# A change to a kernel

A Trainium2 kernel in Tile. Each change is traced through the code before it is run; then its result is given, and at the end why.

## The inputs

From the reference program:

~~~python
kernel_name = 'mk_metaformer_d2_conv_nchw256_5c52e0'
~~~

The reference program's inputs, by name, type and shape:

~~~text
x: float32 [4, 256, 32, 32]
L0_conv_qkv_w: float32 [512, 256]
L0_conv_qkv_b: float32 [512]
L0_conv_proj_w: float32 [256, 256]
L0_conv_proj_b: float32 [256]
L0_conv_pe_w: float32 [256, 1, 3, 3]
L0_conv_pe_b: float32 [256]
L0_conv_g1_w: float32 [128, 256]
L0_conv_g1_b: float32 [128]
L0_conv_g2_w: float32 [1, 128]
L0_conv_g2_b: float32 [1]
L0_ffn_router_w: float32 [8, 256]
L0_ffn_w1: float32 [8, 256, 256]
L0_ffn_b1: float32 [8, 256]
L0_ffn_w2: float32 [8, 256, 256]
L0_ffn_b2: float32 [8, 256]
L1_conv_A_log: float32 [256, 16]
L1_conv_D: float32 [256]
L1_conv_W_delta: float32 [256, 256]
L1_conv_b_delta: float32 [256]
L1_conv_W_B: float32 [256, 16]
L1_conv_W_C: float32 [256, 16]
L1_ffn_Wr: float32 [256, 8]
L1_ffn_br: float32 [8]
L1_ffn_ln_g: float32 [8, 256]
L1_ffn_ln_b: float32 [8, 256]
L1_ffn_W1: float32 [8, 256, 1024]
L1_ffn_b1: float32 [8, 1024]
L1_ffn_W2: float32 [8, 1024, 256]
L1_ffn_b2: float32 [8, 256]
~~~

## The kernel

This version passes the check below. Parts that the changes do not touch are left out, as marked.

~~~python
import math
from contextlib import ExitStack
import concourse.bass as bass
import concourse.tile as tile
from concourse import mybir
from concourse.bass import ts
from concourse.masks import make_identity
from concourse._compat import with_exitstack
F32 = mybir.dt.float32
F16 = mybir.dt.float16
BF16 = mybir.dt.bfloat16
I32 = mybir.dt.int32
AF = mybir.ActivationFunctionType
ALU = mybir.AluOpType
AX = mybir.AxisListType
PSUM = bass.MemoryType.PSUM
P = 128
B = 4
C = 256
CT = C // P
HW = 32
L = HW * HW
NT = L // P
NTA = B * NT
HALF = 512
NHALF = L // HALF
NH = 8
KD = 16
HD = 32
E = 8
HID = 1024
# ... lines 32 to 37 stand in the diff
WIN = 7
WIDE = 256.0
BIG = 2.0 ** 14
@with_exitstack
def metaformer(ctx: ExitStack, tc: tile.TileContext, t: dict, out: bass.AP):
    nc = tc.nc
    cons = ctx.enter_context(tc.tile_pool(name="cons", bufs=1))
    ident = cons.tile([P, P], F32, tag="ident", name="ident")
    make_identity(nc, ident)
    mean_w = cons.tile([P, P], F32, tag="mean_w", name="mean_w")
    nc.vector.memset(mean_w, 1.0 / C)
    ones_row = cons.tile([1, P], F32, tag="ones_row", name="ones_row")
    nc.vector.memset(ones_row, 1.0)
    first = cons.tile([P, E], F32, tag="first", name="first")
    nc.gpsimd.iota(first, [[-1, E]], base=E, channel_multiplier=0,
                   allow_small_or_imprecise_dtypes=True)
    x = [cons.tile([P, CT, L], F32, tag=f"x{b}", name=f"x{b}") for b in range(B)]
    def image(b):
        return t["x"][b].rearrange("(c p) n -> p c n", p=P)
    def load(pool, name, shape, src=None, eng=None):
        w = pool.tile(shape, F32, tag=name, name=name)
        (eng or nc.scalar).dma_start(w, t[name] if src is None else src)
        return w
    def load_rows(pool, name, cols):
        return load(pool, name, [P, CT, cols], t[name].rearrange("(c p) o -> p c o", p=P))
    def layer_norm(dst, src, eps, pool, psum, tag):
        sq = pool.tile([P, CT, L], F32, tag="ln_sq", name="ln_sq")
        for h in range(NHALF):
            cols = ts(h, HALF)
            mean = psum.tile([P, HALF], F32, tag=tag, name="ln_mean")
            for c in range(CT):
                nc.tensor.matmul(mean, mean_w, src[:, c, cols], start=(c == 0), stop=(c == CT - 1))
            for c in range(CT):
                nc.vector.tensor_tensor(dst[:, c, cols], src[:, c, cols], mean, ALU.subtract)
                nc.scalar.activation(sq[:, c, cols], dst[:, c, cols], AF.Square)
        var = psum.tile([P, NT], F32, tag=tag, name="ln_var")
        for n in range(NT):
            for c in range(CT):
                nc.tensor.matmul(var[:, n : n + 1], sq[:, c, ts(n, P)], mean_w[:, 0:1],
                                 start=(c == 0), stop=(c == CT - 1))
        ve = pool.tile([P, NT], F32, tag="ln_ve", name="ln_ve")
        nc.vector.tensor_scalar(ve, var, eps, None, ALU.add)
        sd = pool.tile([P, NT], F32, tag="ln_sd", name="ln_sd")
        nc.scalar.activation(sd, ve, AF.Sqrt)
        r0 = pool.tile([P, NT], F32, tag="ln_r0", name="ln_r0")
        nc.vector.reciprocal(r0, sd)
        rr = pool.tile([P, NT], F32, tag="ln_rr", name="ln_rr")
        nc.vector.tensor_tensor(rr, r0, r0, ALU.mult)
        nc.vector.tensor_tensor(rr, rr, ve, ALU.mult)
        nc.vector.tensor_scalar(rr, rr, -0.5, 1.5, ALU.mult, ALU.add)
        rs = pool.tile([P, NT], F32, tag="ln_rs", name="ln_rs")
        nc.vector.tensor_tensor(rs, r0, rr, ALU.mult)
        for h in range(NHALF):
            rb = psum.tile([P, HALF], F32, tag=tag, name="ln_rb")
            for i in range(HALF // P):
                n = h * (HALF // P) + i
                nc.tensor.matmul(rb[:, ts(i, P)], rs[:, n : n + 1].to_broadcast([P, P]), ident,
# ... lines 95 to 101 stand in the diff
            return pool.tile([P, NTA], F32, tag=name, name=name)
        def wide(a):
            return a.unsqueeze(2).to_broadcast([P, NTA, E])
        prob, red = t3("tk_prob"), t2("tk_red")
        nc.vector.tensor_reduce(red, lg, AX.X, ALU.max)
        nc.vector.tensor_tensor(prob, lg, wide(red), ALU.subtract)
        nc.scalar.activation(prob, prob, AF.Exp)
# ... lines 109 to 115 stand in the diff
            nc.vector.tensor_tensor(score, src, wide(value), ALU.is_equal)
            nc.vector.tensor_tensor(score, score, order, ALU.mult)
            nc.vector.tensor_reduce(red, score, AX.X, ALU.max)
            nc.vector.tensor_tensor(onehot, score, wide(red), ALU.is_equal)
        m1, m2, hot1, hot2 = t2("tk_m1"), t2("tk_m2"), t3("tk_hot1"), t3("tk_hot2")
        best(prob, m1, hot1)
        nc.vector.scalar_tensor_tensor(rest, hot1, -2.0, prob, ALU.mult, ALU.add)
        best(rest, m2, hot2)
        tot = t2("tk_tot")
# ... lines 125 to 130 stand in the diff
        return comb
    def start_acc(acc, comb, b2, pool, psum, tag):
        for g in range(NTA // 4):
            ct_ps = psum.tile([E, 4, P], F32, tag=tag, name="ct_ps")
            for i in range(4):
                nc.tensor.transpose(ct_ps[:, i, :], comb[:, g * 4 + i, :], ident)
            ct = pool.tile([E, 4, P], F32, tag="ct", name="ct")
            nc.scalar.copy(ct, ct_ps)
            for i in range(4):
                y0 = psum.tile([P, C], F32, tag=tag, name="y0")
                nc.tensor.matmul(y0, ct[:, i, :], b2, start=True, stop=True)
                nc.scalar.copy(acc[:, g * 4 + i, :], y0)
    kf = cons.tile([P, 1], F32, tag="kf", name="kf")
    okc = cons.tile([P, 2 * B * NP, R], F32, tag="okc", name="okc")
    with ExitStack() as st:
        wp = st.enter_context(tc.tile_pool(name="a_w", bufs=1))
        wqk = load_rows(wp, "wqk", 4 * P)
        wv = load_rows(wp, "wv", C)
        wproj = load_rows(wp, "wproj", C)
        g1 = load_rows(wp, "g1", P)
        bqk = load(wp, "bqk", [P, 4])
        bv_row = load(wp, "bv_row", [1, C])
        bv_col = load(wp, "bv_col", [P, CT])
        bproj = load(wp, "bproj", [P, CT])
        pe_w = load(wp, "pe_w", [P, CT, 9])
        pe_b = load(wp, "pe_b", [P, CT])
        g1b = load(wp, "g1b", [P, 1])
        g2 = load(wp, "g2", [P, 1])
        g2b = load(wp, "g2b", [P, 1])
        diag = wp.tile([P, CT, 9, P], F32, tag="diag", name="diag")
        for c in range(CT):
            for k in range(9):
                nc.gpsimd.tensor_scalar(diag[:, c, k, :], ident, pe_w[:, c, k : k + 1], None, ALU.mult)
        nc.vector.tensor_scalar(bqk[:, 0:2], bqk[:, 0:2], QS, None, ALU.mult)
        drop = wp.tile([P, P], BF16, tag="drop", name="drop")
        nc.vector.tensor_scalar(drop, ident, -BIG * QS, None, ALU.mult)
# ... lines 167 to 174 left out
        ones = wp.tile([P, HD], F32, tag="ones", name="ones")
        nc.vector.memset(ones, 1.0)
# ... lines 177 to 180 left out
        nc.gpsimd.iota(idx, [[1, WIN + 1]], base=0, channel_multiplier=0,
                       allow_small_or_imprecise_dtypes=True)
        xn = x
        gsum = wp.tile([P, B * NHALF], F32, tag="gsum", name="gsum")
        with tc.tile_pool(name="a_ln", bufs=2) as lp, \
                tc.tile_pool(name="a_lnp", bufs=4, space=PSUM) as psl:
            for b in range(B):
                x_in = lp.tile([P, CT, L], F32, tag="x_in", name="x_in")
                nc.sync.dma_start(x_in, image(b))
                layer_norm(xn[b], x_in, 1e-6, lp, psl, "m")
                for h in range(NHALF):
                    gp = psl.tile([P, HALF], F32, tag="m", name="gp")
# ... lines 193 to 195 left out
                    gr = lp.tile([P, HALF], F32, tag="gr", name="gr")
                    nc.scalar.activation(gr, gp, AF.Relu, bias=g1b)
                    gq = psl.tile([P, HALF], F32, tag="m", name="gq")
                    nc.tensor.matmul(gq, g2.to_broadcast([P, P]), gr, start=True, stop=True)
                    gs = lp.tile([P, HALF], F32, tag="gs", name="gs")
                    i = b * NHALF + h
                    nc.scalar.activation(gs, gq, AF.Sigmoid, bias=g2b, accum_out=gsum[:, i : i + 1])
        def col(name, dt=F32):
            return wp.tile([P, 1], dt, tag=name, name=name)
        nc.vector.tensor_reduce(kf, gsum, AX.X, ALU.add)
        nc.vector.tensor_scalar(kf, kf, 1.0 / B, None, ALU.mult)
        ki, keep, over = col("ki", I32), col("keep"), col("over")
        nc.vector.tensor_copy(ki, kf)
        nc.vector.tensor_copy(keep, ki)
# ... lines 210 to 243 left out
        ends = wp.tile([P, 2, NP, R], F32, tag="ends", name="ends")
# ... lines 245 to 248 left out
        ps1 = st.enter_context(tc.tile_pool(name="a_ps1", bufs=1, space=PSUM))
        wk = st.enter_context(tc.tile_pool(name="a_work", bufs=1))
        p2 = st.enter_context(tc.tile_pool(name="a_p2", bufs=2))
# ... lines 252 to 256 left out
        class Image:
            def __init__(self, b):
# ... lines 259 to 261 left out
                for c in range(CT):
# ... lines 263 to 267 left out
                    nc.scalar.activation(self.vpad[:, c, 1 : HW + 1, 1 : HW + 1],
                                         vp.rearrange("p (r w) -> p r w", w=HW), AF.Identity,
                                         bias=bv_col[:, c : c + 1])
# ... lines 271 to 304 left out
        class Group:
            def __init__(self, b, g):
# ... lines 307 to 319 left out
                tp = wide_ps("ktp")
# ... lines 321 to 344 left out
                sd = p2.tile([P, NP, R], F32, tag="sd", name="sd")
# ... lines 346 to 350 left out
            def begin(self):
                mo, sd = self.mo, self.sd
                self.small = p2.tile([P, NP, R], F32, tag="small", name="small")
                nc.vector.tensor_scalar(self.small, mo[:, 1], 100.0 * QS * QS, None, ALU.is_le)
                br = p2.tile([P, NP, 2, 2, R], F32, tag="br", name="br")
# ... lines 356 to 363 left out
        class Batch:
# ... lines 365 to 371 left out
            def count(self, i, r):
                thr, u = self.cur[:, 0, r : r + 1], self.cur[:, 1, r : r + 1]
                if on_dve(i, r):
                    junk = p2.tile([P, L], BF16, tag="junk_v", name="junk_v", bufs=1)
                    nc.vector.tensor_scalar(junk, self.row(r), thr, None, ALU.is_lt, ALU.add, accum_out=u)
                else:
                    junk = p2.tile([P, L], BF16, tag="junk_a", name="junk_a", bufs=1)
# ... lines 379 to 398 left out
                pick = p2.tile([P, 2, R], I32, tag="pick", name="pick")
# ... lines 400 to 536 left out
    def attention_by_bits(st):
        wp = st.enter_context(tc.tile_pool(name="a_w", bufs=1))
        ps_s = st.enter_context(tc.tile_pool(name="a_ps_s", bufs=2, space=PSUM))
        ps1 = st.enter_context(tc.tile_pool(name="a_ps1", bufs=2, space=PSUM))
# ... lines 541 to 559 left out
        dram = st.enter_context(tc.tile_pool(name="b_dram", bufs=1, space=bass.MemoryType.DRAM))
# ... lines 561 to 564 left out
        p2 = st.enter_context(tc.tile_pool(name="a_p2", bufs=2))
        with tc.For_i(0, B, 1) as b:
# ... lines 567 to 587 left out
            for g in range(2):
# ... lines 589 to 597 left out
                for j in range(4):
# ... lines 599 to 614 left out
                    junk = p2.tile([P, L], F16, tag="junk", name="junk", bufs=1)
                    for n in range(NT):
                        nc.vector.tensor_scalar(junk, s[n], 0.0, None, ALU.is_ge, ALU.add,
                                                accum_out=cnt[:, n : n + 1])
# ... lines 619 to 621 left out
                    for bit in range(30, -1, -1):
                        nc.vector.scalar_tensor_tensor(cand, key, 1 << bit, flip,
                                                       ALU.bitwise_or, ALU.bitwise_xor)
                        for n in range(NT):
                            nc.vector.tensor_scalar(junk, s[n], candf[:, n : n + 1], None, ALU.is_ge, ALU.add,
                                                    accum_out=cnt[:, n : n + 1])
# ... lines 628 to 636 left out
                    for n in range(NT):
                        one = slice(n, n + 1)
# ... lines 639 to 642 left out
                        nc.vector.tensor_scalar(junk, s[n], kthf[:, one], None, ALU.is_gt, ALU.add,
                                                accum_out=gt[:, one])
# ... lines 645 to 650 left out
                        nc.vector.scalar_tensor_tensor(pr, pr, 1.0, rank, ALU.mult, ALU.mult,
                                                       accum_out=den[:, one])
                        pT = p2.tile([P, NT, P], F32, tag="pT", name="pT")
                        for h in range(NHALF):
                            tp = ps1.tile([P, 4, P], F32, tag="tp", name="tp")
# ... lines 656 to 666 left out
            for c in range(CT):
                for h in range(NHALF):
# ... lines 669 to 674 left out
                    for i in range(4):
                        nc.tensor.matmul(ap_[:, ts(i, P)], oT[:, h * 4 + i, ts(c, P)], ident,
                                         start=False, stop=(i == 3))
                    nc.scalar.activation(a[:, c, ts(h, HALF)], ap_, AF.Identity, bias=pe_b[:, c : c + 1])
            for c in range(CT):
                for h in range(NHALF):
# ... lines 681 to 684 left out
                    xs = xb[:, c, ts(h, HALF)]
                    nc.vector.scalar_tensor_tensor(xs, pp, bproj[:, c : c + 1], xs, ALU.add, ALU.add)
            nc.sync.dma_start(x_out[bass.ds(b, 1)].rearrange("o (c p) n -> p (o c) n", p=P), xb)
        for i in range(B):
            nc.sync.dma_start(x[i], x_out[i].rearrange("(c p) n -> p c n", p=P))
    bad = cons.tile([1, 1], I32, tag="bad", name="bad")
    with tc.tile_pool(name="g_ps", bufs=1, space=PSUM) as pool_p, tc.tile_pool(name="g_sb", bufs=1) as pool_s:
        fine = pool_s.tile([P, 1], F32, tag="fine", name="fine")
        nc.vector.tensor_reduce(fine, okc, AX.XY, ALU.min)
        tot = pool_p.tile([P, 1], F32, tag="tot", name="tot")
        nc.tensor.matmul(tot, mean_w, fine, start=True, stop=True)
        nc.vector.tensor_scalar(bad, tot[0:1], (P - 0.5) / C, None, ALU.is_lt)
    again = nc.values_load(bad[0:1, 0:1], min_val=0, max_val=1,
                           skip_runtime_bounds_check_because="a comparison gives 0 or 1")
    with tc.If(again > 0), ExitStack() as st:
        attention_by_bits(st)
    with ExitStack() as st:
        wp = st.enter_context(tc.tile_pool(name="m0_w", bufs=1))
        p2 = st.enter_context(tc.tile_pool(name="m0_p2", bufs=2))
        psl = st.enter_context(tc.tile_pool(name="m0_psl", bufs=1, space=PSUM))
        ps2 = st.enter_context(tc.tile_pool(name="m0_ps2", bufs=2, space=PSUM))
        ps3 = st.enter_context(tc.tile_pool(name="m0_ps3", bufs=3, space=PSUM))
        rw = load_rows(wp, "rw0", E)
        b1 = load(wp, "b1_0", [P, E, CT])
        b2 = load(wp, "b2_0", [E, C])
        w1 = wp.tile([P, E, CT, C], F32, tag="w1", name="w1")
        w2 = wp.tile([P, E, CT, C], F32, tag="w2", name="w2")
        for e in range(E):
            nc.sync.dma_start(w1[:, e], t["w1_0"][e].rearrange("(c p) f -> p c f", p=P))
            nc.sync.dma_start(w2[:, e], t["w2_0"][e].rearrange("(c p) f -> p c f", p=P))
        tn = [wp.tile([P, CT, L], F32, tag=f"tn{b}", name=f"tn{b}") for b in range(B)]
        lg = psl.tile([P, NTA, E], F32, tag="lg", name="lg")
        for b in range(B):
            layer_norm(tn[b], x[b], 1e-5, p2, ps2, "m")
            nc.gpsimd.tensor_tensor(x[b], x[b], tn[b], ALU.add)
            for n in range(NT):
                for c in range(CT):
                    nc.tensor.matmul(lg[:, b * NT + n, :], tn[b][:, c, ts(n, P)], rw[:, c, :],
                                     start=(c == 0), stop=(c == CT - 1))
        comb = top2(lg, wp)
        acc = wp.tile([P, NTA, C], F32, tag="acc", name="acc")
        start_acc(acc, comb, b2, p2, ps2, "m")
        for e in range(E):
            for b in range(B):
                for h in range(NHALF):
                    hid = p2.tile([P, CT, HALF], F32, tag="hid", name="hid", bufs=3)
                    for f in range(CT):
                        hp = ps3.tile([P, HALF], F32, tag="hp", name="hp")
                        for c in range(CT):
                            nc.tensor.matmul(hp, w1[:, e, c, ts(f, P)], tn[b][:, c, ts(h, HALF)],
                                             start=(c == 0), stop=(c == CT - 1))
                        nc.scalar.activation(hid[:, f, :], hp, AF.Gelu, bias=b1[:, e, f : f + 1])
                    for i in range(4):
                        n = b * NT + h * 4 + i
                        y = ps2.tile([P, C], F32, tag="y", name="y")
                        for f in range(CT):
                            nc.tensor.matmul(y, hid[:, f, ts(i, P)], w2[:, e, f, :],
                                             start=(f == 0), stop=(f == CT - 1))
                        nc.vector.scalar_tensor_tensor(acc[:, n, :], y, comb[:, n, e : e + 1], acc[:, n, :],
                                                       ALU.mult, ALU.add)
        for b in range(B):
            for c in range(CT):
                for h in range(NHALF):
                    tp = ps2.tile([P, 4, P], F32, tag="m", name="tp")
                    for i in range(4):
                        nc.tensor.transpose(tp[:, i, :], acc[:, b * NT + h * 4 + i, ts(c, P)], ident)
                    xs = x[b][:, c, ts(h, HALF)]
                    nc.vector.tensor_tensor(xs, tp.rearrange("p a b -> p (a b)"), xs, ALU.add)
    with ExitStack() as st:
        wp = st.enter_context(tc.tile_pool(name="s_w", bufs=1))
        p1 = st.enter_context(tc.tile_pool(name="s_p1", bufs=1))
        p2 = st.enter_context(tc.tile_pool(name="s_p2", bufs=2))
        dram = st.enter_context(tc.tile_pool(name="s_dram", bufs=2, space=bass.MemoryType.DRAM))
        ps_m = st.enter_context(tc.tile_pool(name="s_ps_m", bufs=2, space=PSUM))
        ps_h = st.enter_context(tc.tile_pool(name="s_ps_h", bufs=2, space=PSUM))
        ps_y = st.enter_context(tc.tile_pool(name="s_ps_y", bufs=1, space=PSUM))
        wd = load_rows(wp, "wd", C)
        wbc = load_rows(wp, "wbc", 2 * NS)
        bd = load(wp, "bd", [P, CT])
        dsk = load(wp, "dskip", [P, CT])
        am = load(wp, "a_log", [P, CT, NS])
        nc.scalar.activation(am, am, AF.Exp)
        nc.vector.tensor_scalar(am, am, -1.0, None, ALU.mult)
        def rows_flipped(a):
            return a.rearrange("p (r w) -> p r w", w=HW)[:, ::-1, :]
        def cols_flipped(a):
            return a.rearrange("p (r w) -> p w r", w=HW)[:, ::-1, :]
        def grid(a):
            return a.rearrange("p (r w) -> p r w", w=HW)
        class Prep:
            def __init__(self, b):
                self.b = b
                self.delta = p2.tile([P, CT, L], F32, tag="delta", name="delta")
                self.dx = p2.tile([P, CT, L], F32, tag="dx", name="dx")
                self.bc = dram.tile([2 * NS, L], F32, tag="bc_d", name="bc_d")
            def steps(self):
# ... lines 781 to 783 left out
                for h in range(NHALF):
                    cols = ts(h, HALF)
                    mean = ps_m.tile([P, HALF], F32, tag="m", name="ln_mean")
                    for c in range(CT):
                        nc.tensor.matmul(mean, mean_w, x[b][:, c, cols], start=(c == 0), stop=(c == CT - 1))
                    yield
                    for c in range(CT):
                        nc.vector.tensor_tensor(xm[:, c, cols], x[b][:, c, cols], mean, ALU.subtract)
                        nc.scalar.activation(sq[:, c, cols], xm[:, c, cols], AF.Square)
                yield
                var = ps_m.tile([P, NT], F32, tag="m", name="ln_var")
                for n in range(NT):
                    for c in range(CT):
                        nc.tensor.matmul(var[:, n : n + 1], sq[:, c, ts(n, P)], mean_w[:, 0:1],
                                         start=(c == 0), stop=(c == CT - 1))
                yield
                ve, sd, r0, rr, rs = (p1.tile([P, NT], F32, tag=f"ln_{i}", name=f"ln_{i}")
                                      for i in ("ve", "sd", "r0", "rr", "rs"))
                nc.vector.tensor_scalar(ve, var, 1e-6, None, ALU.add)
                nc.scalar.activation(sd, ve, AF.Sqrt)
                yield
                nc.vector.reciprocal(r0, sd)
                nc.vector.tensor_tensor(rr, r0, r0, ALU.mult)
                nc.vector.tensor_tensor(rr, rr, ve, ALU.mult)
                nc.vector.tensor_scalar(rr, rr, -0.5, 1.5, ALU.mult, ALU.add)
                nc.vector.tensor_tensor(rs, r0, rr, ALU.mult)
                for h in range(NHALF):
                    rb = ps_m.tile([P, HALF], F32, tag="m", name="ln_rb")
                    for i in range(HALF // P):
                        n = h * (HALF // P) + i
                        nc.tensor.matmul(rb[:, ts(i, P)], rs[:, n : n + 1].to_broadcast([P, P]), ident,
# ... lines 815 to 820 left out
                for h in range(NHALF):
# ... lines 822 to 825 left out
                    nc.scalar.copy(bc[:, ts(h, HALF)], bp)
                nc.sync.dma_start(self.bc, bc)
                yield
                for c in range(CT):
                    for h in range(NHALF):
                        cols = ts(h, HALF)
# ... lines 832 to 851 left out
                        nc.vector.scalar_tensor_tensor(x[b][:, c, cols], xm[:, c, cols], dsk[:, c : c + 1],
                                                       x[b][:, c, cols], ALU.mult, ALU.add)
                    yield
        class Scan:
# ... lines 856 to 862 left out
            def inputs(self):
# ... lines 864 to 873 left out
                nc.scalar.copy(grid(self.u_r), rows_flipped(self.u))
                nc.scalar.copy(grid(self.u_c), cols_flipped(self.u))
            def direction(self, i):
# ... lines 877 to 888 left out
                if i == 0:
                    self.hp = ps_h.tile([P, L], F32, tag="hp", name="hp")
                for h in range(NHALF):
                    nc.tensor.matmul(self.hp[:, ts(h, HALF)], ident, view[:, ts(h, HW // NHALF), :],
                                     start=(i == 0), stop=(i == 3))
            def output(self, y):
                yc = p2.tile([P, L], F32, tag="yc", name="yc")
                nc.vector.tensor_tensor(yc, self.hp, self.cb, ALU.mult)
                for h in range(NHALF):
                    nc.tensor.matmul(y[:, ts(h, HALF)], ident, yc[:, ts(h, HALF)],
                                     start=(self.s == 0), stop=(self.s == NS - 1))
                if self.s == NS - 1:
                    xs = x[self.b][:, self.c]
                    nc.vector.scalar_tensor_tensor(xs, y, 0.25, xs, ALU.mult, ALU.add)
        preps = [Prep(0)]
        for _ in preps[0].steps():
            pass
        order = [(b, c, s) for b in range(B) for c in range(CT) for s in range(NS)]
        scans, steps, y, ys = [], iter(()), None, []
        AHEAD = 2
        for i in range(len(order) + AHEAD):
            if i < len(order):
                b, c, s = order[i]
                scans.append(Scan(preps[b], c, s))
                scans[i].rows()
            k = i - 1
            if 0 <= k < len(order):
                scans[k].inputs()
            k = i - 2
            if k < 0:
                continue
            b, c, s = order[k]
            if c == 0 and s == 0 and b + 1 < B:
                preps.append(Prep(b + 1))
                steps = preps[-1].steps()
            ys.append(ps_y.tile([P, L], F32, tag="y", name="y") if s == 0 else ys[-1])
            scans[k].direction(0)
            if k > 0:
                scans[k - 1].output(ys[k - 1])
            for d in (1, 2, 3):
                scans[k].direction(d)
            next(steps, None)
# ... lines 931 to 996 stand in the diff
    f = np.float32
    a = {}
    def cols(v):
        v = v.reshape(*v.shape[:-1], -1, P)
        return np.moveaxis(v, -1, 0)
    a["x"] = i["x"].reshape(B, C, L)
    w = i["L0_conv_qkv_w"].reshape(NH, 2 * KD + HD, C)
    bias = i["L0_conv_qkv_b"].reshape(NH, 2 * KD + HD)
    wqk = np.zeros((C, 2, NH, 32), f)
    bqk = np.zeros((2, NH, 32), f)
    for k in range(2):
        wqk[:, k, :, :KD] = w[:, k * KD : (k + 1) * KD].transpose(2, 0, 1)
        bqk[k, :, :KD] = bias[:, k * KD : (k + 1) * KD]
    a["wqk"] = wqk.reshape(C, 4 * P)
    a["bqk"] = cols(bqk.reshape(4 * P))
    a["wv"] = w[:, 2 * KD :].reshape(C, C).T
    a["bv_row"] = bias[:, 2 * KD :].reshape(1, C)
    a["bv_col"] = cols(bias[:, 2 * KD :].reshape(C))
    a["wproj"] = i["L0_conv_proj_w"].T
    a["bproj"] = cols(i["L0_conv_proj_b"])
    a["pe_w"] = i["L0_conv_pe_w"].reshape(CT, P, 9).transpose(1, 0, 2)
    a["pe_b"] = cols(i["L0_conv_pe_b"])
    a["g1"] = i["L0_conv_g1_w"].T
    a["g1b"] = i["L0_conv_g1_b"].reshape(P, 1)
    a["g2"] = i["L0_conv_g2_w"].reshape(P, 1)
    a["g2b"] = np.repeat(i["L0_conv_g2_b"].reshape(1, 1), P, axis=0)
    a["rw0"] = i["L0_ffn_router_w"].T
    a["w1_0"] = i["L0_ffn_w1"]
    a["b1_0"] = cols(i["L0_ffn_b1"])
# ... lines 1026 to 1028 left out
    a["dskip"] = cols(i["L1_conv_D"])
    a["wd"] = i["L1_conv_W_delta"]
    a["bd"] = cols(i["L1_conv_b_delta"])
    a["wbc"] = np.concatenate([i["L1_conv_W_B"], i["L1_conv_W_C"]], axis=1)
    a["wr1"] = i["L1_ffn_Wr"]
    a["br1"] = i["L1_ffn_br"].reshape(1, E)
    a["ln_g1"] = cols(i["L1_ffn_ln_g"])
    a["ln_b1"] = cols(i["L1_ffn_ln_b"])
    a["w1_1"] = i["L1_ffn_W1"]
    a["b1_1"] = cols(i["L1_ffn_b1"])
    a["w2_1"] = i["L1_ffn_W2"]
    a["b2_1"] = i["L1_ffn_b2"]
    return {k: np.ascontiguousarray(v) for k, v in a.items()}
def kernel(**inputs):
# ... lines 1043 to 1046 left out
    for name, v in _layout(inputs).items():
        arrays[f"in_{name}"] = v
        args[name] = nc.dram_tensor(f"in_{name}", v.shape, mybir.dt.from_np(v.dtype), kind="ExternalInput").ap()
    out = nc.dram_tensor("out_0", (B, C, L), F32, kind="ExternalOutput").ap()
# ... lines 1051 to 1053 left out
    return r.results[0]["out_0"].reshape(B, C, HW, HW)
~~~

## The check

Each version is built for the chip and then run in the instruction-level simulator with its race detector on. The run must end, and the outputs must be finite and agree with the reference within bounds. A version can fail by a data race, a semaphore race, a deadlock, NaN or inf, wrong values, a read of memory that it has not written, or a refusal by the build. The simulator fills memory that was never written with NaN and refuses most reads of bytes that still belong to an earlier tile. Tile gives a tile its slot at its first write; tiles of one tag take their slots in the order in which the code first writes them, while other ready work may be reordered; a deadlock over slots is found when the kernel is built. The race detector takes semaphore waits and drains, with what follows from them, as order. Queue order serves between TensorE's matmuls and transposes, except in the row-tile case below; on another engine it does not order a compute instruction's write after an earlier compute instruction's read, whatever the distance. It also counts as data races, when nothing orders them, two engines on one PSUM bank and 32-partition quadrant, reads included; two matmuls from different row tiles of one tiling mode into one bank and quadrant; and two Pool instructions in which different Q7 cores both read or both write the same 16 partitions, the cores being counted from each operand's start partition. A wait on an engine's compute instruction covers its earlier compute instructions. Most reads of SBUF or PSUM bytes last written under another tensor's name are refused, padding included.

## Change 1, to the kernel above

~~~diff
--- before.py
+++ after.py
@@ -32,6 +32,8 @@
 NF = HID // P
 NS = 16
 SCALE = KD ** -0.5
+T = 256
+NTILE = 2 * B * L // T + E - 1
 NP = NT // 2
 R = 8
 QS = 2.0 ** -10
@@ -95,7 +97,7 @@
                                  start=True, stop=True)
             for c in range(CT):
                 nc.vector.tensor_tensor(dst[:, c, ts(h, HALF)], dst[:, c, ts(h, HALF)], rb, ALU.mult)
-    def top2(lg, pool):
+    def top2(lg, pool, hots=None, wts=None, keep=None):
         def t3(name):
             return pool.tile([P, NTA, E], F32, tag=name, name=name)
         def t2(name):
@@ -109,7 +111,8 @@
         nc.vector.tensor_reduce(red, prob, AX.X, ALU.add)
         nc.vector.reciprocal(red, red)
         nc.vector.tensor_tensor(prob, prob, wide(red), ALU.mult)
-        score, rest, comb = t3("tk_score"), t3("tk_rest"), t3("tk_comb")
+        score, rest = t3("tk_score"), t3("tk_rest")
+        comb = (keep or pool).tile([P, NTA, E], F32, tag="tk_comb", name="tk_comb")
         order = first.unsqueeze(1).to_broadcast([P, NTA, E])
         def best(src, value, onehot):
             nc.vector.tensor_reduce(value, src, AX.X, ALU.max)
@@ -125,6 +128,10 @@
         nc.vector.tensor_tensor(tot, m1, m2, ALU.add)
         nc.vector.tensor_scalar(tot, tot, 1e-12, None, ALU.max)
         nc.vector.reciprocal(tot, tot)
+        if hots is not None:
+            hots += [hot1, hot2]
+            for k, m in enumerate((m1, m2)):
+                nc.vector.tensor_tensor(wts[:, k], m, tot, ALU.mult)
         nc.vector.tensor_tensor(comb, hot1, hot2, ALU.add)
         nc.vector.tensor_tensor(comb, comb, prob, ALU.mult)
         nc.vector.tensor_tensor(comb, comb, wide(tot), ALU.mult)
@@ -931,66 +938,210 @@
         scans[-1].output(ys[-1])
     with ExitStack() as st:
         wp = st.enter_context(tc.tile_pool(name="m1_w", bufs=1))
-        p2 = st.enter_context(tc.tile_pool(name="m1_p2", bufs=2))
-        psl = st.enter_context(tc.tile_pool(name="m1_psl", bufs=1, space=PSUM))
-        ps2 = st.enter_context(tc.tile_pool(name="m1_ps2", bufs=2, space=PSUM))
-        ps3 = st.enter_context(tc.tile_pool(name="m1_ps3", bufs=3, space=PSUM))
+        dram = st.enter_context(tc.tile_pool(name="m1_dram", bufs=1, space=bass.MemoryType.DRAM))
+        slots_x = dram.tile([NTILE * T, C], F32, tag="slots_x", name="slots_x")
+        slots_y = dram.tile([NTILE * T, C], F32, tag="slots_y", name="slots_y")
         rw = load_rows(wp, "wr1", E)
         br = load(wp, "br1", [1, E])
-        lng = load(wp, "ln_g1", [P, E, CT])
-        lnb = load(wp, "ln_b1", [P, E, CT])
-        b1 = load(wp, "b1_1", [P, E, NF])
         b2 = load(wp, "b2_1", [E, C])
-        tn = [wp.tile([P, CT, L], F32, tag=f"tn{b}", name=f"tn{b}") for b in range(B)]
-        lg = psl.tile([P, NTA, E], F32, tag="lg", name="lg")
-        with tc.tile_pool(name="m1_ln", bufs=1) as lp:
+        w2 = wp.tile([P, E, NF, C], F32, tag="w2", name="w2")
+        for e in range(E):
+            nc.sync.dma_start(w2[:, e], t["w2_1"][e].rearrange("(f p) d -> p f d", p=P))
+        def small(name, shape, dt=F32):
+            return wp.tile([P, *shape], dt, tag=name, name=name)
+        lg = small("lg", [NTA, E])
+        slot = small("slot", [2, NTA], I32)
+        wts = small("wts", [2, NTA])
+        which = wp.tile([1, NTILE], I32, tag="which", name="which")
+        with ExitStack() as sa:
+            pa = sa.enter_context(tc.tile_pool(name="m1_a", bufs=1))
+            psa = sa.enter_context(tc.tile_pool(name="m1_psa", bufs=3, space=PSUM))
+            psl = sa.enter_context(tc.tile_pool(name="m1_psl", bufs=1, space=PSUM))
+            def tmp(name, shape, dt=F32):
+                return pa.tile([P, *shape], dt, tag=name, name=name)
+            before = tmp("before", [P])
+            nc.gpsimd.memset(before, 1.0)
+            nc.gpsimd.affine_select(out=before, in_=before, pattern=[[1, P]], compare_op=ALU.is_gt,
+                                    fill=0.0, base=0, channel_multiplier=-1)
+            ones = tmp("ones", [P])
+            nc.vector.memset(ones, 1.0)
+            br_ps = psl.tile([P, E], F32, tag="lg", name="br_ps")
+            nc.tensor.matmul(br_ps, ones_row, br, start=True, stop=True)
+            brs = tmp("brs", [E])
+            nc.vector.tensor_copy(brs, br_ps)
+            tok = tmp("tok", [NTA, C])
+            var = tmp("var", [NTA])
+            lg_ps = psl.tile([P, NTA, E], F32, tag="lg", name="lg_ps")
             for b in range(B):
-                xt = lp.tile([P, CT, L], F32, tag="xt", name="xt", bufs=2)
-                layer_norm(xt, x[b], 1e-5, lp, ps2, "m")
-                for n in range(NT):
+                d = pa.tile([P, CT, L], F32, tag="d", name="d", bufs=2)
+                for h in range(NHALF):
+                    cols = ts(h, HALF)
+                    mean = psa.tile([P, HALF], F32, tag="m", name="mean")
                     for c in range(CT):
-                        nc.tensor.matmul(lg[:, b * NT + n, :], xt[:, c, ts(n, P)], rw[:, c, :],
-                                         start=(c == 0), stop=False)
-                    nc.tensor.matmul(lg[:, b * NT + n, :], ones_row, br, start=False, stop=True)
-                layer_norm(tn[b], xt, 1e-5, lp, ps2, "m")
-        comb = top2(lg, wp)
-        acc = wp.tile([P, NTA, C], F32, tag="acc", name="acc")
-        start_acc(acc, comb, b2, p2, ps2, "m")
-        for e in range(E):
-            w1 = p2.tile([P, CT, HID], F32, tag="w1", name="w1")
-            nc.sync.dma_start(w1, t["w1_1"][e].rearrange("(c p) f -> p c f", p=P))
-            w2 = p2.tile([P, NF, C], F32, tag="w2", name="w2")
-            nc.sync.dma_start(w2, t["w2_1"][e].rearrange("(f p) d -> p f d", p=P))
+                        nc.tensor.matmul(mean, mean_w, x[b][:, c, cols], start=(c == 0), stop=(c == CT - 1))
+                    for c in range(CT):
+                        nc.vector.tensor_tensor(d[:, c, cols], x[b][:, c, cols], mean, ALU.subtract)
+                for a in range(NT // 2):
+                    tp = psa.tile([P, 2, C], F32, tag="t", name="tp")
+                    for i in range(2):
+                        for c in range(CT):
+                            nc.tensor.transpose(tp[:, i, ts(c, P)], d[:, c, ts(a * 2 + i, P)], ident)
+                    n = b * NT + a * 2
+                    nc.vector.tensor_copy(tok[:, n : n + 2], tp)
+                    for i in range(2):
+                        junk = pa.tile([P, C], BF16, tag="junk", name="junk", bufs=2)
+                        nc.scalar.activation(junk, tp[:, i], AF.Square, accum_out=var[:, n + i : n + i + 1])
+                    for i in range(2):
+                        for c in range(CT):
+                            nc.tensor.matmul(lg_ps[:, n + i, :], d[:, c, ts(a * 2 + i, P)], rw[:, c, :],
+                                             start=(c == 0), stop=(c == CT - 1))
+            def rsqrt(dst, v):
+                sd, r0 = tmp("rs_sd", [NTA]), tmp("rs_r0", [NTA])
+                nc.scalar.activation(sd, v, AF.Sqrt)
+                nc.vector.reciprocal(r0, sd)
+                nc.vector.tensor_tensor(sd, r0, r0, ALU.mult)
+                nc.vector.tensor_tensor(sd, sd, v, ALU.mult)
+                nc.vector.tensor_scalar(sd, sd, -0.5, 1.5, ALU.mult, ALU.add)
+                nc.vector.tensor_tensor(dst, r0, sd, ALU.mult)
+            ve, s1, s2 = tmp("ve", [NTA]), tmp("s1", [NTA]), tmp("s2", [NTA])
+            nc.vector.tensor_scalar(var, var, 1.0 / C, None, ALU.mult)
+            nc.vector.tensor_scalar(ve, var, 1e-5, None, ALU.add)
+            rsqrt(s1, ve)
+            nc.vector.tensor_tensor(ve, s1, s1, ALU.mult)
+            nc.vector.tensor_tensor(ve, ve, var, ALU.mult)
+            nc.vector.tensor_scalar(ve, ve, 1e-5, None, ALU.add)
+            rsqrt(s2, ve)
+            nc.vector.tensor_tensor(s2, s2, s1, ALU.mult)
+            nc.vector.tensor_tensor(lg, lg_ps, s1.unsqueeze(2).to_broadcast([P, NTA, E]), ALU.mult)
+            nc.vector.tensor_tensor(lg, lg, brs.unsqueeze(1).to_broadcast([P, NTA, E]), ALU.add)
+            for n in range(NTA):
+                nc.vector.tensor_scalar(tok[:, n], tok[:, n], s2[:, n : n + 1], None, ALU.mult)
+            comb = top2(lg, pa, hots := [], wts, wp)
+            both = tmp("both", [NTA, E])
+            nc.vector.tensor_tensor(both, hots[0], hots[1], ALU.add)
+            flat = both.rearrange("p n e -> p (n e)")
+            pre = psa.tile([P, NTA, E], F32, tag="m", name="pre")
+            nc.tensor.matmul(pre.rearrange("p n e -> p (n e)"), before, flat, start=True, stop=True)
+            tot = psa.tile([P, NTA, E], F32, tag="m", name="tot")
+            nc.tensor.matmul(tot.rearrange("p n e -> p (n e)"), ones, flat, start=True, stop=True)
+            tote = tmp("tote", [E, NTA])
+            nc.vector.tensor_copy(tote, tot.rearrange("p n e -> p e n"))
+            keep = tmp("keep", [E, NTA])
+            nc.vector.memset(keep, 1.0)
+            nc.vector.memset(keep[:, :, 0:1], 0.0)
+            cum = tmp("cum", [E, NTA])
+            nc.vector.tensor_tensor_scan(cum.rearrange("p e n -> p (e n)"), keep.rearrange("p e n -> p (e n)"),
+                                         tote.rearrange("p e n -> p (e n)"), 0.0, ALU.mult, ALU.add)
+            steps = tmp("steps", [NTA * P // T])
+            nc.gpsimd.iota(steps, [[T, NTA * P // T]], base=0, channel_multiplier=0,
+                           allow_small_or_imprecise_dtypes=True)
+            more = tmp("more", [E, NTA * P // T])
+            nc.vector.tensor_tensor(more, cum[:, :, NTA - 1 : NTA].to_broadcast([P, E, NTA * P // T]),
+                                    steps.unsqueeze(1).to_broadcast([P, E, NTA * P // T]), ALU.is_gt)
+            tiles, ends, firsts, one = tmp("tiles", [E]), tmp("ends", [E]), tmp("firsts", [E]), tmp("one", [E])
+            nc.vector.tensor_reduce(tiles, more, AX.X, ALU.add)
+            nc.vector.memset(one, 1.0)
+            nc.vector.tensor_tensor_scan(ends, one, tiles, 0.0, ALU.mult, ALU.add)
+            nc.vector.tensor_tensor(firsts, ends, tiles, ALU.subtract)
+            nc.vector.tensor_scalar(firsts, firsts, float(T), None, ALU.mult)
+            place = tmp("place", [E, NTA])
+            nc.vector.tensor_tensor(place, cum, tote, ALU.subtract)
+            nc.vector.tensor_tensor(place, place, firsts.unsqueeze(2).to_broadcast([P, E, NTA]), ALU.add)
+            nc.vector.tensor_tensor(place, place, pre.rearrange("p n e -> p e n"), ALU.add)
+            pick = tmp("pick", [NTA, E])
+            slotf = tmp("slotf", [NTA])
+            for k in range(2):
+                nc.vector.tensor_tensor(pick, hots[k], place.rearrange("p e n -> p n e"), ALU.mult)
+                nc.vector.tensor_reduce(slotf, pick, AX.X, ALU.add)
+                nc.vector.tensor_copy(slot[:, k], slotf)
+            ids = tmp("ids", [NTILE])
+            nc.gpsimd.iota(ids, [[1, NTILE]], base=0, channel_multiplier=0, allow_small_or_imprecise_dtypes=True)
+            past = tmp("past", [NTILE, E])
+            nc.vector.tensor_tensor(past, ids.unsqueeze(2).to_broadcast([P, NTILE, E]),
+                                    ends.unsqueeze(1).to_broadcast([P, NTILE, E]), ALU.is_ge)
+            expert = tmp("expert", [NTILE])
+            nc.vector.tensor_reduce(expert, past, AX.X, ALU.add)
+            nc.vector.tensor_scalar(expert, expert, float(E - 1), None, ALU.min)
+            nc.vector.tensor_copy(which, expert[0:1])
+            for n in range(NTA):
+                for k in range(2):
+                    nc.gpsimd.indirect_dma_start(
+                        out=slots_x, out_offset=bass.IndirectOffsetOnAxis(ap=slot[:, k, n : n + 1], axis=0),
+                        in_=tok[:, n], in_offset=None)
+        with ExitStack() as sb:
+            pb = sb.enter_context(tc.tile_pool(name="m1_b", bufs=2))
+            ps_t = sb.enter_context(tc.tile_pool(name="m1_ps_t", bufs=2, space=PSUM))
+            ps_h = sb.enter_context(tc.tile_pool(name="m1_ps_h", bufs=3, space=PSUM))
+            ps_y = sb.enter_context(tc.tile_pool(name="m1_ps_y", bufs=2, space=PSUM))
+            for i in range(NTILE):
+                e = nc.values_load(which[0:1, i : i + 1], engines=[mybir.EngineType.SP, mybir.EngineType.DVE],
+                                   min_val=0, max_val=E - 1,
+                                   skip_runtime_bounds_check_because="the minimum with E - 1 of a count")
+                w1 = pb.tile([P, CT, HID], F32, tag="w1", name="w1")
+                nc.sync.dma_start(w1, t["w1_1"][bass.ds(e, 1)].rearrange("o (c p) f -> p (o c) f", p=P))
+                lng = pb.tile([P, CT], F32, tag="lng", name="lng")
+                nc.sync.dma_start(lng, t["ln_g1"][:, bass.ds(e, 1)].rearrange("p o c -> p (o c)"))
+                lnb = pb.tile([P, CT], F32, tag="lnb", name="lnb")
+                nc.sync.dma_start(lnb, t["ln_b1"][:, bass.ds(e, 1)].rearrange("p o c -> p (o c)"))
+                b1 = pb.tile([P, NF], F32, tag="b1", name="b1")
+                nc.sync.dma_start(b1, t["b1_1"][:, bass.ds(e, 1)].rearrange("p o f -> p (o f)"))
+                xs = pb.tile([P, T // P, C], F32, tag="xs", name="xs")
+                nc.sync.dma_start(xs, slots_x[ts(i, T)].rearrange("(a p) c -> p a c", p=P))
+                w2e = pb.tile([P, NF, C], F32, tag="w2e", name="w2e")
+                nc.vector.tensor_copy(w2e, w2[:, bass.ds(e, 1)].rearrange("p o f d -> p (o f) d"))
+                tp = ps_t.tile([P, CT, T], F32, tag="tp", name="tp")
+                for a in range(T // P):
+                    for c in range(CT):
+                        nc.tensor.transpose(tp[:, c, ts(a, P)], xs[:, a, ts(c, P)], ident)
+                xe = pb.tile([P, CT, T], F32, tag="xe", name="xe")
+                for c in range(CT):
+                    nc.vector.tensor_scalar(xe[:, c], tp[:, c], lng[:, c : c + 1], lnb[:, c : c + 1],
+                                            ALU.mult, ALU.add)
+                hid = pb.tile([P, NF, T], F32, tag="hid", name="hid")
+                for f in range(NF):
+                    if f % 2 == 0:
+                        hp = ps_h.tile([P, 2, T], F32, tag="hp", name="hp")
+                    for c in range(CT):
+                        nc.tensor.matmul(hp[:, f % 2], w1[:, c, ts(f, P)], xe[:, c],
+                                         start=(c == 0), stop=(c == CT - 1))
+                    nc.scalar.activation(hid[:, f], hp[:, f % 2], AF.Gelu, bias=b1[:, f : f + 1])
+                yp = ps_y.tile([P, T // P, C], F32, tag="yp", name="yp")
+                for a in range(T // P):
+                    for f in range(NF):
+                        nc.tensor.matmul(yp[:, a], hid[:, f, ts(a, P)], w2e[:, f, :],
+                                         start=(f == 0), stop=(f == NF - 1))
+                ys = pb.tile([P, T // P, C], F32, tag="ys", name="ys")
+                nc.vector.tensor_copy(ys, yp)
+                nc.sync.dma_start(slots_y[ts(i, T)].rearrange("(a p) c -> p a c", p=P), ys)
+        with ExitStack() as sc:
+            pc = sc.enter_context(tc.tile_pool(name="m1_c", bufs=4))
+            ps_o = sc.enter_context(tc.tile_pool(name="m1_ps_o", bufs=2, space=PSUM))
+            ps_c = sc.enter_context(tc.tile_pool(name="m1_ps_c", bufs=2, space=PSUM))
             for b in range(B):
-                xe = p2.tile([P, CT, L], F32, tag="xe", name="xe", bufs=1)
-                for c in range(CT):
-                    nc.gpsimd.tensor_scalar(xe[:, c], tn[b][:, c], lng[:, e, c : c + 1], lnb[:, e, c : c + 1],
-                                            ALU.mult, ALU.add)
-                for h in range(NHALF):
-                    hid = p2.tile([P, NF, HALF], F32, tag="hid", name="hid")
-                    for f in range(NF):
-                        hp = ps3.tile([P, HALF], F32, tag="hp", name="hp")
-                        for c in range(CT):
-                            nc.tensor.matmul(hp, w1[:, c, ts(f, P)], xe[:, c, ts(h, HALF)],
-                                             start=(c == 0), stop=(c == CT - 1))
-                        nc.scalar.activation(hid[:, f, :], hp, AF.Gelu, bias=b1[:, e, f : f + 1])
+                for h in range(NHALF):
+                    op = [ps_o.tile([P, 4, P], F32, tag=f"op{c}", name="op") for c in range(CT)]
                     for i in range(4):
                         n = b * NT + h * 4 + i
-                        y = ps2.tile([P, C], F32, tag="y", name="y")
-                        for f in range(NF):
-                            nc.tensor.matmul(y, hid[:, f, ts(i, P)], w2[:, f, :],
-                                             start=(f == 0), stop=(f == NF - 1))
-                        nc.vector.scalar_tensor_tensor(acc[:, n, :], y, comb[:, n, e : e + 1], acc[:, n, :],
-                                                       ALU.mult, ALU.add)
-        for b in range(B):
-            for c in range(CT):
-                for h in range(NHALF):
-                    tp = ps2.tile([P, 4, P], F32, tag="m", name="tp")
-                    for i in range(4):
-                        nc.tensor.transpose(tp[:, i, :], acc[:, b * NT + h * 4 + i, ts(c, P)], ident)
-                    xs = x[b][:, c, ts(h, HALF)]
-                    nc.vector.tensor_tensor(xs, tp.rearrange("p a b -> p (a b)"), xs, ALU.add)
-            nc.sync.dma_start(out[b].rearrange("(c p) n -> p c n", p=P), x[b])
+                        ct_ps = ps_c.tile([E, P], F32, tag="ct_ps", name="ct_ps")
+                        nc.tensor.transpose(ct_ps, comb[:, n, :], ident)
+                        ct = pc.tile([E, P], F32, tag="ct", name="ct")
+                        nc.scalar.copy(ct, ct_ps)
+                        for c in range(CT):
+                            nc.tensor.matmul(op[c][:, i], b2[:, ts(c, P)], ct, start=(i == 0), stop=False)
+                        for k in range(2):
+                            yk = pc.tile([P, C], F32, tag=f"y{k}", name="yk", bufs=8)
+                            nc.gpsimd.indirect_dma_start(
+                                out=yk, out_offset=None, in_=slots_y,
+                                in_offset=bass.IndirectOffsetOnAxis(ap=slot[:, k, n : n + 1], axis=0))
+                            dg = pc.tile([P, P], F32, tag=f"dg{k}", name="dg")
+                            nc.vector.tensor_scalar(dg, ident, wts[:, k, n : n + 1], None, ALU.mult)
+                            for c in range(CT):
+                                nc.tensor.matmul(op[c][:, i], yk[:, ts(c, P)], dg, start=False,
+                                                 stop=(k == 1 and i == 3))
+                    for c in range(CT):
+                        xs = x[b][:, c, ts(h, HALF)]
+                        nc.vector.tensor_tensor(xs, op[c].rearrange("p a b -> p (a b)"), xs, ALU.add)
+                nc.sync.dma_start(out[b].rearrange("(c p) n -> p c n", p=P), x[b])
 def _layout(i):
     import numpy as np
     i = {k: np.asarray(v) for k, v in i.items()}
~~~

### Trace

1. Diff in order.
   - Constants: `T = 256`, `NTILE = 2 * B * L // T + E - 1`.
   - `top2`: new arguments `hots, wts, keep`; `comb` may come from another pool, and `wts[:, k]` is written.
   - MoE 1 pools: DRAM tiles `slots_x`, `slots_y`, plus resident `w2`, `lg`, `slot`, `wts`, `which`.
   - Phase a: norm, routing logits in `lg_ps`, `tok`, prefix counts, `slot`, `which`, and 64 indirect scatters into `slots_x`.
   - Phase b: 39 tiles, each loading expert weights by register and 256 rows of `slots_x`, then writing `slots_y`.
   - Phase c: gathers of `slots_y`, weighted by diagonal matmuls into `op0`/`op1`, then added to `x` and stored.

2. Numbers. `2*4*1024//256 + 7` is 32 + 7 = 39 tiles. The rows in each DRAM tile are 39 * 256 = 9984. NTA is 32, and `NTA * P // T` is 16. One expert can get at most 4096 tokens, which is 16 tiles, so 16 thresholds suffice.

3. Is SBUF exceeded? `x` takes 32 KiB and the other `cons` tiles about 3. `w2` is 8*8*256*4 = 64 KiB, and the other `wp` tiles add about 4. Phase a adds `tok` 32, `d` 16 and some 15 KiB of small tiles, about 166 in all. Phase b adds w1 16, w2e 16, hid 16, xs 4, xe 4, ys 4, about 163 in all. The Trainium skill's SBUF page gives about 208 usable, so this closes.

4. PSUM banks. Phase a: tags `m` and `t` at 3 each plus `lg`, 7 banks. Phase b: 2 + 3 + 2 = 7. Phase c: `op0`, `op1` at 2 each plus `ct_ps` 2, 6 banks. Each tile is at most 2 KiB. `br_ps` and `lg_ps` share one slot, but `tensor_copy(brs, br_ps)` ends the first use before `lg_ps` is written. No cycle arises.

5. Accumulation flags. In `op[c]`, only i = 0 uses `start=True`, which clears the bank's bits. For i = 1, `b2` with `start=False` meets clear bits on its own 128 columns and overwrites, and the two `yk` matmuls then add. That follows the first-matmul-only idiom of the Trainium skill's PSUM page. `hp`, `yp` and `lg_ps` groups start and stop one after another, so a later start clears only finished groups. The ACT reads of `hp[:, 0]` beside TensorE writes to `hp[:, 1]` are the same tile and bank, which Tile serialises.

6. Routing arithmetic. `before[p, j]` keeps 1 where j - p > 0, so `pre` counts earlier partitions. The scan with `keep` zero at n = 0 gives `cum` per expert, and `cum - tote` is the count before block n. `more` counts thresholds below the total, that is ceil(count / 256). `firsts = (ends - tiles) * 256`. Example: expert 0 with 1000 tokens gets 4 tiles, so its slots are 0..999 and expert 1 starts at 1024. All slots are distinct. `expert` for tile i counts `ends <= i`, clamped to 7. The values are right.

7. Norm. `d` is centred, `s1 = rsqrt(var + eps)`, the second variance is `s1*s1*var`, and `s2*s1` scales `tok`. Logits are `d . rw * s1 + brs`. These match the removed double norm. `slot` and `wts` are written for both k before the scatters and gathers.

8. Operands. GpSimd runs only memset, affine_select, iota and indirect DMAs, all on SBUF or DRAM. VectorE ops take at most one PSUM tensor (`place` + `pre`, `lg_ps` with a broadcast). The dynamic slices keep a size-one dimension folded with its neighbour. The walrus as a positional argument parses. These close.

9. Order between phases. Scatters name the whole of `slots_x`, and the loads name its rows, so Tile's access tracking makes the loads wait. The `slots_y` gathers wait for all 39 stores in the same way. `which` is written before `values_load`. No unordered pair appears.

10. Who writes each byte of `slots_x` before `xs` is read? The only writers are the 64 scatters of 128 rows: `out=slots_x, ... in_=tok[:, n]`. They write 64 * 128 = 8192 distinct rows of 9984. No memset or zero DMA to `slots_x` is in the hunk. The reader is `nc.sync.dma_start(xs, slots_x[ts(i, T)]...)` for every i from 0 to 38, all 9984 rows. So 9984 - 8192 = 1792 rows are read without any write, whatever the input.

11. First, middle and last trips. Tile 0 is full if expert 0 has at least 256 tokens. With 1000 tokens, tile 3 covers 768..1023 and rows 1000..1023 are unwritten. Tile 38 lies past `ends[7]` unless every expert wastes nearly a whole tile; otherwise all its 256 rows are unwritten, and it still runs with the clamped expert 7.

12. Does it stay harmless? Padding rows become columns of `xe`, then columns of `hid`, then rows of `yp`. If the transpose passes elements through, they stay apart from real tokens, and phase c gathers only real slots, so a real chip might give a finite output. The check, however, fills unwritten memory with NaN and fails a read of memory not written. `xs` and `tp` take those bytes in regardless of whether they reach `out`. Nothing printed initialises them.

13. Forecast. Routing, space, flags and ordering close. The one certain fault on every schedule is the load of 1792 unwritten padding rows of `slots_x`, met at the first partly filled tile. A report as NaN on the way is the nearest alternative, but the read itself comes first, so a read of unwritten memory is expected.

Verdict before the run: it reads memory that it has not written, or goes out of bounds (chance of passing: 22 in 100).

### Result

The version produced NaN or inf.

~~~text
NonfiniteError: slots_x_28317 has 25088 nan elements, 38.28125%
~~~

## Trying a fix

Steps 10 and 11 found it. The 25088 nan elements are 38.28125% of 65536, one `xs` load of 256 rows by 256: 98 unscattered rows of `slots_x`. Every padding row needs a finite value before the scatters. `slots_y` is stored in full.

~~~diff
--- before.py
+++ after.py
@@ -960,4 +960,8 @@
             def tmp(name, shape, dt=F32):
                 return pa.tile([P, *shape], dt, tag=name, name=name)
+            blank = tmp("blank", [T // P, C])
+            nc.vector.memset(blank, 0.0)
+            for i in range(NTILE):
+                nc.sync.dma_start(slots_x[ts(i, T)].rearrange("(a p) c -> p a c", p=P), blank)
             before = tmp("before", [P])
             nc.gpsimd.memset(before, 1.0)
~~~

The 39 stores cover all 9984 rows, and they precede the scatters in the code, so Tile makes each scatter wait for the zeros beneath it. Padding rows then become `lnb` in `xe` and stay finite. `blank` adds 2 KiB to about 166 KiB of phase a. The remaining risk is a fault in phase b or c that the early stop hid, such as the register-indexed copy or the gathers; a pass is likelier. Chance of passing: 83 in 100.

The patched version passed the check.

The run confirms that zeros under the padding rows are enough for the check; the patched version was not run on a chip. The patch cures the fault and keeps the whole change. The scatters take their rows from `slot` and name the whole of `slots_x`, so each must now follow all 39 zero stores, not only those beneath its own rows. The feared later fault in phase b or c did not appear.

## Why change 1 failed

The rule comes from the check's statement: memory that was never written holds NaN, and a version can fail by a read of it. Before the change, layer-norm results in `tn` went to the experts through `xe`, written in full, so no padding existed. Now each expert's slots start on a multiple of `T`, and its last tile may be partly filled.

Harm on a chip is unclear (not run). Phase c gathers only real slots, but in a partly filled block of 128 rows, padding shares an `nc.tensor.transpose` with real rows. The Trainium skill's TensorE page gives it as `out = in.T @ identity`. Computed as a plain product, a stale NaN or inf times the zeros of the identity would give NaN in the columns of real tokens; neither run shows what the chip does.

The trace in hindsight. The forecast was not right on the kind of failure: it expected a refused read of unwritten memory, and the run reported NaN. The cause was right, and step 10 decided it.

Step 13 is false: "a read of unwritten memory is expected"; the message is `NonfiniteError` on `slots_x`. Step 12's "fills unwritten memory with NaN and fails a read of memory not written" holds; here the failing read was reported through the NaN fill.

Step 11 is false in "unless every expert wastes nearly a whole tile": 39 tiles need 1792 wasted rows in total, which seven experts at 255 and one at 7 give.

Step 12's "If the transpose passes elements through" was a guess that neither run settles. The patched version puts zeros there, so its pass does not depend on it.

To carry over. When a change scatters rows into a padded DRAM buffer and then loads whole tiles, compare rows written with rows read and look for an initial fill. In this run the unwritten padding was reported as NaN in the buffer that the load reads.
